# Earlier chunk-1 scan schedule in block 0, and the mixing layer's low-half weight split shared by the vector and Pool engines on per-tile semaphores

A Trainium2 kernel in raw Bass, reviewed for correctness before it was run.

## The reference

~~~python
import numpy as np
import jax
import jax.numpy as jnp
def _softmax(x, axis=-1):
    return jax.nn.softmax(x, axis=axis)
def _gelu(x):
    return jax.nn.gelu(x, approximate=True)
def _silu(x):
    return jax.nn.silu(x)
def _sigmoid(x):
    return jax.nn.sigmoid(x)
def _layernorm(x, axis=-1, eps=1e-05):
    m = jnp.mean(x, axis=axis, keepdims=True)
    v = jnp.var(x, axis=axis, keepdims=True)
    return (x - m) / jnp.sqrt(v + eps)
def _scatter_add(tgt, idx, src, axis=0):
    return tgt.at[idx].add(src)
def _segment_sum(src, seg, n):
    return jax.ops.segment_sum(src, seg, n)
kernel_name = 'mk_adaln_d1_jaxref_r8_0d29f3'
def setup_inputs(seed: int=0):
    np.random.seed(seed)
    _w = jnp.asarray
    def _L0_attn_setup():
        import jax, jax.numpy as jnp
        import numpy as np
        EPS = 1.1920929e-07
        def _rms(x):
            return x * jax.lax.rsqrt(jnp.mean(x * x, axis=-1, keepdims=True) + EPS)
        key = jax.random.key(seed)
        k0, k1, k2, k3 = jax.random.split(key, 4)
        B, S, D, DFF = (4, 256, 256, 1024)
        x = jax.random.normal(k0, (B, S, D), dtype=jnp.float32)
        w_qkv = jax.random.normal(k1, (3 * D, D), dtype=jnp.float32) * 0.02
        w_swiglu = jax.random.normal(k2, (2 * DFF, D), dtype=jnp.float32) * 0.02
        w_out = jax.random.normal(k3, (D, DFF), dtype=jnp.float32) * 0.02
        return {'x': x, 'w_qkv': w_qkv, 'w_swiglu': w_swiglu, 'w_out': w_out}
    _L0_attn_in = _L0_attn_setup()
    def _L0_ffn_setup():
        import jax, jax.numpy as jnp
        import numpy as np
        DIM_IN = 256
        DIM_HIDDEN = 1024
        key = jax.random.key(seed)
        k_x, k_g, k_u, k_d = jax.random.split(key, 4)
        s_in = 1.0 / np.sqrt(DIM_IN)
        s_hid = 1.0 / np.sqrt(DIM_HIDDEN)
        x = jax.random.normal(k_x, (4, 256, DIM_IN), dtype=jnp.float32)
        w_gate = jax.random.uniform(k_g, (DIM_HIDDEN, DIM_IN), jnp.float32, -s_in, s_in)
        w_up = jax.random.uniform(k_u, (DIM_HIDDEN, DIM_IN), jnp.float32, -s_in, s_in)
        w_down = jax.random.uniform(k_d, (DIM_IN, DIM_HIDDEN), jnp.float32, -s_hid, s_hid)
        return {'x': x, 'w_gate': w_gate, 'w_up': w_up, 'w_down': w_down}
    _L0_ffn_in = _L0_ffn_setup()
    _L0_c = _w((lambda *s: np.random.randn(*s).astype(np.float32) * 0.05)(1, 256))
    _L0_wmod = _w((lambda *s: np.random.randn(*s).astype(np.float32) * 0.05)(256, 6 * 256) * 256 ** (-0.5))
    _d = {'L0_attn_x': _L0_attn_in['x'], 'L0_attn_w_qkv': _L0_attn_in['w_qkv'], 'L0_attn_w_swiglu': _L0_attn_in['w_swiglu'], 'L0_attn_w_out': _L0_attn_in['w_out'], 'L0_ffn_w_gate': _L0_ffn_in['w_gate'], 'L0_ffn_w_up': _L0_ffn_in['w_up'], 'L0_ffn_w_down': _L0_ffn_in['w_down'], 'L0_c': _L0_c, 'L0_wmod': _L0_wmod}
    _x0 = _d['L0_attn_x']
    _d['L0_attn_x'] = jax.random.normal(jax.random.fold_in(jax.random.key(seed), 1), (1, 2048, 256), dtype=_x0.dtype)
    del _x0
    return _d
def reference(L0_attn_x, L0_attn_w_qkv, L0_attn_w_swiglu, L0_attn_w_out, L0_ffn_w_gate, L0_ffn_w_up, L0_ffn_w_down, L0_c, L0_wmod):
    def _L0_attn_ref(x, w_qkv, w_swiglu, w_out):
        import jax, jax.numpy as jnp
        import numpy as np
        EPS = 1.1920929e-07
        def _rms(x):
            return x * jax.lax.rsqrt(jnp.mean(x * x, axis=-1, keepdims=True) + EPS)
        qkv = _rms(x) @ w_qkv.T
        q, k, v = jnp.split(qkv, 3, axis=-1)
        q = _rms(q)
        k = _rms(k)
        w = jnp.exp(k)
        kv_cum = jnp.cumsum(w * v, axis=1)
        w_cum = jnp.cumsum(w, axis=1)
        y = jax.nn.sigmoid(q) * (kv_cum / (w_cum + 1e-06))
        uv = y @ w_swiglu.T
        u, g = jnp.split(uv, 2, axis=-1)
        return x + u * jax.nn.silu(g) @ w_out.T
    def _L0_ffn_ref(x, w_gate, w_up, w_down):
        import jax, jax.numpy as jnp
        import numpy as np
        DIM_IN = 256
        DIM_HIDDEN = 1024
        gate = jnp.einsum('bsd,hd->bsh', x, w_gate)
        up = jnp.einsum('bsd,hd->bsh', x, w_up)
        gated = jax.nn.silu(gate) * up
        return jnp.einsum('bsh,dh->bsd', gated, w_down)
    x = L0_attn_x
    mod = (_silu(L0_c) @ L0_wmod).reshape(L0_c.shape[0], 6, 1, -1)
    sa, ca, ga, sb, cb, gb = (mod[:, 0], mod[:, 1], mod[:, 2], mod[:, 3], mod[:, 4], mod[:, 5])
    ga = (2 * (ga >= 0) - 1) * jnp.maximum(jnp.abs(ga), 0.25)
    gb = (2 * (gb >= 0) - 1) * jnp.maximum(jnp.abs(gb), 0.25)
    h = _layernorm(x, axis=-1) * (1 + ca) + sa
    x = x + ga * _L0_attn_ref(h, L0_attn_w_qkv, L0_attn_w_swiglu, L0_attn_w_out)
    h = _layernorm(x, axis=-1) * (1 + cb) + sb
    x = x + gb * _L0_ffn_ref(h, L0_ffn_w_gate, L0_ffn_w_up, L0_ffn_w_down)
    return x
_drawn_inputs = setup_inputs
def setup_inputs(seed=0):
    import zlib
    import numpy as np
    out = dict(_drawn_inputs(seed))
    spreads = {}
    factors = {'L0_attn_w_qkv': 8.0,
     'L0_attn_w_swiglu': 8.0,
     'L0_attn_w_out': 8.0,
     'L0_ffn_w_gate': 8.0,
     'L0_ffn_w_up': 8.0,
     'L0_ffn_w_down': 8.0}
    for name, (base, spread) in spreads.items():
        noise = np.random.default_rng([zlib.crc32(name.encode()), seed]).standard_normal(out[name].shape)
        drawn = base * np.exp(spread * noise) if base else spread * noise
        out[name] = jnp.asarray(drawn.astype(out[name].dtype))
    for name, factor in factors.items():
        out[name] = (out[name] * factor).astype(out[name].dtype)
    return out
~~~

## The kernel before

This version passed the check below.

Parts that the change does not touch are left out, as marked.

~~~python
import concourse.bass as bass
from concourse import mybir
from contextlib import ExitStack
P = 128
S, D, F = 2048, 256, 1024
CH = 512
NC = S // CH
TT = CH // P
KD = D // P
J = F // P
LN_EPS = 1e-05
RMS_EPS = 1.1920929e-07
CUM_EPS = 1e-06
GATE_MIN = 0.25
MIX, FFN = 0, 1
BLOCKS = [(MIX, 0)]
for _c in range(NC - 1):
    BLOCKS += [(MIX, _c + 1), (FFN, _c)]
BLOCKS.append((FFN, NC - 1))
NB = len(BLOCKS)
LN_EXP, SILU = "natural_log_exp_and_others", "silu_and_others"
LAG = 2
HS_SLOTS = LAG + 1
PROJECT_IN = {1: 2, 3: 3}
SCAN_IN = {0: 1, 2: 2, 4: 3}
SCAN_AT = {0: 3, 2: 1, 4: 1}
TRANSIT = [(w, 0) for w in "hkqvs"] + [(w, 1) for w in "hkqvs"]
for _b in range(1, NB + 1):
    _mix = BLOCKS[_b - 1][0] == MIX
    if _b in PROJECT_IN:
        TRANSIT += [("back", _b - 1)] + [(w, PROJECT_IN[_b]) for w in "hkq"]
        TRANSIT += [("x", BLOCKS[_b - 1][1])] * _mix + [("v", PROJECT_IN[_b])]
    else:
        TRANSIT += [("s", SCAN_IN.get(_b))] * (_b in SCAN_IN) + [("back", _b - 1)]
        TRANSIT += [("x", BLOCKS[_b - 1][1])] * _mix
PARTS = "kqv"
def turn(what, which):
    return TRANSIT.index((what, which))
def adaln_kernel(nc, x_d, c_d, wmod_d, wqkv_d, wmix_up_d, wmix_out_d, wffn_up_d, wffn_down_d, out_d):
    f32, f32r = mybir.dt.float32, mybir.dt.float32r
    ACT, ALU = mybir.ActivationFunctionType, mybir.AluOpType
    ctx = ExitStack()
    with ctx:
# ... lines 44 to 55 left out
        def split_pair(name, shape):
            hi = place(name + "_hi", shape, f32r)
            lo = place(name + "_lo", shape, f32r)
            return hi, lo, place(name + "_raw", shape, f32, offset=names[name + "_lo"])
        wqkv_hi, wqkv_lo, wqkv_raw = split_pair("wqkv", [P, 3, KD, D])
        up_hi, up_lo, up_raw, down_hi, down_lo, down_raw = ([None, None] for _ in range(6))
        for layer, name in ((MIX, "mix"), (FFN, "ffn")):
            up_hi[layer], up_lo[layer], up_raw[layer] = split_pair(name + "_up", [P, J, KD, 2, P])
            down_hi[layer], down_lo[layer], down_raw[layer] = split_pair(name + "_down", [P, J, D])
# ... lines 65 to 104 left out
        def pb(name):
            return ctx.enter_context(nc.psum_tensor(name, [P, CH], f32))
# ... lines 107 to 109 left out
        tr_ps = [pb(f"tr_ps{n}") for n in range(2)]
        r_q = sq_q[:, 0, :]
        def k_squares(c):
            return sq_k0 if c == 0 else sq_k
        def sem(name):
            return ctx.enter_context(nc.semaphore(name))
        c_in, wqkv_in = sem("c_in"), sem("wqkv_in")
        wmod_in = [sem(f"wmod_in{n}") for n in range(2)]
        tok_in = [sem(f"tok_in{n}") for n in range(NC)]
        up_in, down_in = ([sem(f"{n}_in{layer}") for layer in (MIX, FFN)] for n in ("up", "down"))
        consts, ident_ok, ones_ok = sem("consts"), sem("ident_ok"), sem("ones_ok")
        silu_c_ok, wide_ok = sem("silu_c_ok"), sem("wide_ok")
        mod_ps_ok, mod_ok, cols_ok = sem("mod_ps_ok"), sem("mod_ok"), sem("cols_ok")
        dve_step, pool_step, act_step = sem("dve_step"), sem("pool_step"), sem("act_step")
        wqkv_hi_ok, wqkv_lo_ok = sem("wqkv_hi_ok"), sem("wqkv_lo_ok")
        w_hi_ok, w_lo_ok = ([sem(f"{n}{layer}") for layer in (MIX, FFN)] for n in ("w_hi_ok", "w_lo_ok"))
        stats_ok, rstd_ok, norm_ok = sem("stats_ok"), sem("rstd_ok"), sem("norm_ok")
        h_ok, h_sum_ok, h_rms_ok, hs_ok = sem("h_ok"), sem("h_sum_ok"), sem("h_rms_ok"), sem("hs_ok")
        resid_ok = sem("resid_ok")
        tr_full = [sem(f"tr_full{n}") for n in range(2)]
        tr_free = [sem(f"tr_free{n}") for n in range(2)]
        h_hi_ok, h_lo_ok = sem("h_hi_ok"), sem("h_lo_ok")
        sq_ok, ss_ok, qkv_ok = sem("sq_ok"), sem("ss_ok"), sem("qkv_ok")
        rk_ok, rq_ok, kn_ok, qn_ok, w_ok, e_ok = (sem(n) for n in ("rk_ok", "rq_ok", "kn_ok", "qn_ok", "w_ok", "e_ok"))
        den_ok, ln_ok, guess_ok = sem("den_ok"), sem("ln_ok"), sem("guess_ok")
        y_ok, y_hi_ok, y_lo_ok = (sem(n) for n in ("y_ok", "y_hi_ok", "y_lo_ok"))
        gate_full, up_full, silu_ok, hid_ok, hid_hi_ok, hid_lo_ok, down_done = (
            sem(n) for n in ("gate_full", "up_full", "silu_ok", "hid_ok", "hid_hi_ok", "hid_lo_ok", "down_done"))
        out_taken, x2_ok, stats2_ok, rstd2_ok = sem("out_taken"), sem("x2_ok"), sem("stats2_ok"), sem("rstd2_ok")
        x2_fm_ok, x2_hi_ok, x2_lo_ok = sem("x2_fm_ok"), sem("x2_hi_ok"), sem("x2_lo_ok")
        final_ok, stored = sem("final_ok"), sem("stored")
        def sums_of_squares(engine, wait_ge, link, c):
            for n, (what, sq) in enumerate((("k", k_squares(c)), ("q", sq_q))):
                for f in range(KD):
                    wait_ge(tr_free[f], turn(what, c) + 1)
                if c >= 1:
                    wait_ge(tr_full[n], turn("s", c - 1) + 1)
                link(engine.tensor_tensor(sq[:, 0, :], sq[:, 0, :], sq[:, 1, :], ALU.add))
                link(engine.tensor_scalar(ss_hi[:, n, :], sq[:, 0, :], 1.0, 0.0, ALU.mult, ALU.add))
                engine.tensor_tensor(ss_lo[:, n, :], sq[:, 0, :], ss_hi[:, n, :].bitcast(f32), ALU.subtract).then_inc(ss_ok, 1)
        def y_low(engine, wait_ge, c):
            if c >= 1:
                wait_ge(up_full, J * (BLOCKS.index((MIX, c - 1)) + 1))
            for f in range(KD):
                wait_ge(y_hi_ok, KD * c + f + 1)
                engine.tensor_tensor(y_lo[:, f, :], v_fm[:, f, :], y_hi[:, f, :].bitcast(f32), ALU.subtract).then_inc(y_lo_ok, 1)
        block = ctx.enter_context(nc.Block())
        @block.sync
        def _(sp):
            sp.dma_start(c_sb[:, :], c_d).then_inc(c_in, 16)
            sp.dma_start(wmod[:, :, 0:2 * D], wmod_d[:, :, 0:2 * D]).then_inc(wmod_in[0], 16)
            tok_v = x_d.rearrange("a (c t p) d -> p (a c) t d", p=P, t=TT)
            sp.dma_start(tok[:, 0], tok_v[:, 0]).then_inc(tok_in[0], 16)
            sp.dma_start(wqkv_raw[:, :, :, :], wqkv_d).then_inc(wqkv_in, 16)
            sp.dma_start(wmod[:, :, 2 * D:6 * D], wmod_d[:, :, 2 * D:6 * D]).then_inc(wmod_in[1], 16)
            sp.dma_start(tok[:, 1], tok_v[:, 1]).then_inc(tok_in[1], 16)
            half = J // 2
            for n in range(2):
                sp.dma_start(up_raw[MIX][:, n * half:(n + 1) * half], wmix_up_d[:, n * half:(n + 1) * half]).then_inc(up_in[MIX], 16)
            sp.dma_start(down_raw[MIX][:, :, :], wmix_out_d).then_inc(down_in[MIX], 16)
            for n in range(2):
                sp.dma_start(up_raw[FFN][:, n * half:(n + 1) * half], wffn_up_d[:, n * half:(n + 1) * half]).then_inc(up_in[FFN], 16)
            sp.dma_start(down_raw[FFN][:, :, :], wffn_down_d).then_inc(down_in[FFN], 16)
            for c in range(2, NC):
                sp.dma_start(tok[:, c], tok_v[:, c]).then_inc(tok_in[c], 16)
            out_v = out_d.rearrange("a (c t p) d -> p (a c) t d", p=P, t=TT)
            for c in range(NC):
                for f in range(2):
                    sp.wait_ge(tr_free[f], turn("back", BLOCKS.index((FFN, c))) + 1)
                    sp.dma_start(out_v[:, c, 2 * f:2 * f + 2], tok[:, c, 2 * f:2 * f + 2]).then_inc(stored, 16)
            sp.wait_ge(stored, 16 * 2 * NC)
        @block.tensor
        def _(pe):
            def modulation():
                pe.wait_ge(wide_ok, KD)
                pe.wait_ge(wmod_in[0], 16)
                for k in range(KD):
                    last = nc.tensor.matmul(gate_ps[0][:, :], silu_c_wide[:, k, :], wmod[:, k, 0:2 * D], start=k == 0, stop=k == KD - 1)
                last.then_inc(mod_ps_ok, 1)
            def modulation_gate():
                pe.wait_ge(wmod_in[1], 16)
                for k in range(KD):
                    last = nc.tensor.matmul(gate_ps[1][:, 0:D], silu_c_wide[:, k, :], wmod[:, k, 2 * D:3 * D], start=k == 0, stop=k == KD - 1)
# ... lines 193 to 201 left out
            def transit_transpose(what, which, src):
                n = turn(what, which)
                for f in range(KD):
                    if n >= 1:
                        pe.wait_ge(tr_free[f], n)
                    for t in range(TT):
                        last = nc.tensor.transpose(tr_ps[f][:, t * P:(t + 1) * P], src[:, t, f * P:(f + 1) * P], ident[:, :])
                    last.then_inc(tr_full[f], 1)
            def transit_h(c):
                pe.wait_ge(hs_ok, c + 1)
                transit_transpose("h", c, hs_tok)
            def transit_x(c):
                pe.wait_ge(x2_ok, c + 1)
                transit_transpose("x", c, x2_tok)
            def transit_back(b):
                n = turn("back", b)
                pe.wait_ge(out_taken, KD * (b + 1))
                for g in range(2):
                    pe.wait_ge(tr_free[g], n)
                    for u in range(2):
                        for f in range(KD):
# ... lines 223 to 225 left out
                    last.then_inc(tr_full[g], 1)
            def project(what, c):
                part = PARTS.index(what)
                n = turn(what, c)
                if what == "k":
                    for f in range(KD):
                        pe.wait_ge(tr_free[f], turn("h", c) + 1)
                if c == 0:
                    pe.wait_ge(wqkv_lo_ok, part + 1)
                for f in range(KD):
                    pe.wait_ge(tr_free[f], n)
                    cols_f = slice(f * P, (f + 1) * P)
                    for k in range(KD):
# ... lines 239 to 241 left out
                    last.then_inc(tr_full[f], 1)
            def sums(c):
                n = turn("s", c)
                for f in range(2):
                    pe.wait_ge(ss_ok, 2 * c + f + 1)
                    pe.wait_ge(tr_free[f], n)
                    nc.tensor.matmul(tr_ps[f][:, :], ones_r[:, :], ss_hi[:, f, :], start=True, stop=False)
                    nc.tensor.matmul(tr_ps[f][:, :], ones_r[:, :], ss_lo[:, f, :], start=False, stop=True).then_inc(tr_full[f], 1)
            def hidden_tile(t):
                b, j = divmod(t, J)
                layer, c = BLOCKS[b]
                src_hi, src_lo = (y_hi, y_lo) if layer == MIX else (x2_hi, x2_lo)
                if j == 0:
                    pe.wait_ge(y_lo_ok if layer == MIX else x2_lo_ok, KD * (c + 1))
                if c == 0:
                    pe.wait_ge(w_lo_ok[layer], 2 * j + 1)
                hi, lo = up_hi[layer], up_lo[layer]
                for which, bank, taken, full in ((1, gate_ps[t % 2], silu_ok, gate_full), (0, up_ps[t % 2], hid_ok, up_full)):
                    if t >= 2:
                        pe.wait_ge(taken, t - 1)
                    for k in range(KD):
                        nc.tensor.matmul(bank[:, :], hi[:, j, k, which, :], src_hi[:, k, :], start=k == 0, stop=False)
                        nc.tensor.matmul(bank[:, :], hi[:, j, k, which, :], src_lo[:, k, :], start=False, stop=False)
                        last = nc.tensor.matmul(bank[:, :], lo[:, j, k, which, :], src_hi[:, k, :], start=False, stop=k == KD - 1)
                    last.then_inc(full, 1)
            def down_tile(t):
                b, j = divmod(t, J)
                layer, c = BLOCKS[b]
                pe.wait_ge(hid_lo_ok, t + 1)
                if c == 0:
                    pe.wait_ge(w_lo_ok[layer], 2 * j + 2)
                if j == 0 and b >= 1:
                    pe.wait_ge(out_taken, KD * b)
                hi, lo = down_hi[layer], down_lo[layer]
                s = t % HS_SLOTS
                for f in range(KD):
                    cols_f = slice(f * P, (f + 1) * P)
                    nc.tensor.matmul(out_ps[f][:, :], hi[:, j, cols_f], hid_hi[:, s, :], start=j == 0, stop=False)
                    nc.tensor.matmul(out_ps[f][:, :], hi[:, j, cols_f], hid_lo[:, s, :], start=False, stop=False)
                    last = nc.tensor.matmul(out_ps[f][:, :], lo[:, j, cols_f], hid_hi[:, s, :], start=False, stop=j == J - 1)
                last.then_inc(down_done, 1)
            modulation()
            pe.wait_ge(ident_ok, 1)
            transit_h(0)
            modulation_gate()
            for what in "kqv":
                project(what, 0)
            pe.wait_ge(ones_ok, 1)
            sums(0)
            modulation_columns()
            pe.wait_ge(cols_ok, 1)
            for t in range(NB * J):
                b, j = divmod(t, J)
                hidden_tile(t)
                if t >= LAG:
                    down_tile(t - LAG)
                if b == 0:
                    if j == 0:
                        transit_h(1)
                    if 1 <= j < 4:
                        project("kqv"[j - 1], 1)
                    if j == 3:
                        sums(1)
                elif b in PROJECT_IN:
                    c = PROJECT_IN[b]
                    if j == 2:
                        transit_back(b - 1)
                    if j == 3:
                        transit_h(c)
                    if j in (4, 5):
                        project("kq"[j - 4], c)
                    if j == 6 and BLOCKS[b - 1][0] == MIX:
                        transit_x(BLOCKS[b - 1][1])
                    if j == 7:
                        project("v", c)
                elif b in SCAN_IN:
                    if j == 0:
# ... lines 319 to 321 left out
                    if j == 7:
                        transit_x(BLOCKS[b - 1][1])
                else:
                    if j == 2:
                        transit_back(b - 1)
                    if j == 6 and BLOCKS[b - 1][0] == MIX:
                        transit_x(BLOCKS[b - 1][1])
            for t in range(NB * J - LAG, NB * J):
# ... lines 330 to 332 left out
        def _(act):
            def take_h(c):
                n = turn("h", c)
                for f in range(KD):
                    act.wait_ge(tr_full[f], n + 1)
                    nc.scalar.activation(h_hi[:, f, :], tr_ps[f][:, :], ACT.Copy).then_inc(h_hi_ok, 1)
            def take_squares(what, c):
                dst, sq = (q_fm, sq_q) if what == "q" else (k_fm, k_squares(c))
                n = turn(what, c)
# ... lines 342 to 379 left out
            def y_high(c):
                if c >= 1:
                    act.wait_ge(up_full, J * (BLOCKS.index((MIX, c - 1)) + 1))
                for f in range(KD):
                    act.wait_ge(y_ok, KD * c + f + 1)
# ... lines 385 to 402 left out
            def take_x(c):
# ... lines 404 to 408 left out
                if c >= 1:
                    act.wait_ge(up_full, J * (BLOCKS.index((FFN, c - 1)) + 1))
                for f in range(KD):
                    act.wait_ge(tr_free[f], n + 1)
                    nc.scalar.activation(x2_hi[:, f, :], x2_fm[:, f, :], ACT.Copy).then_inc(x2_hi_ok, 1)
            def split_hi(layer, j):
                nc.scalar.activation(up_hi[layer][:, j], up_raw[layer][:, j], ACT.Copy).then_inc(w_hi_ok[layer], 1)
                nc.scalar.activation(down_hi[layer][:, j], down_raw[layer][:, j], ACT.Copy).then_inc(w_hi_ok[layer], 1)
            def silu_tile(t):
                act.wait_ge(gate_full, t + 1)
# ... lines 419 to 434 left out
            take_h(0)
            take_squares("k", 0)
            take_squares("q", 0)
            take_v(0)
            rms_factors(0)
            exp_k(0)
            exp_q(0)
            act.wait_ge(up_in[MIX], 32)
            act.wait_ge(down_in[MIX], 16)
            for j in range(J // 2):
                split_hi(MIX, j)
            recip_guess(0)
            nc.scalar.preload_act_table_set(SILU)
            y_high(0)
            h_squares(1)
            for j in range(J // 2, J):
                split_hi(MIX, j)
            act.wait_ge(cols_ok, 1)
            for t in range(NB * J + 1):
                b, j = divmod(t, J)
                if t < NB * J:
                    silu_tile(t)
                if t >= 1:
                    hi_tile(t - 1)
                if b == NB:
                    break
                if b == 0:
                    if j == 0:
                        take_h(1)
                    if j in (1, 2):
                        take_squares("kq"[j - 1], 1)
                    if j == 3:
                        take_v(1)
                if b in SCAN_IN:
                    if j == SCAN_AT[b]:
                        nc.scalar.preload_act_table_set(LN_EXP)
                        rms_factors(SCAN_IN[b])
                    if j == SCAN_AT[b] + 1:
                        nc.scalar.preload_act_table_set(LN_EXP)
                        exp_k(SCAN_IN[b])
                        exp_q(SCAN_IN[b])
                    if j == SCAN_AT[b] + 3:
                        nc.scalar.preload_act_table_set(LN_EXP)
                        recip_guess(SCAN_IN[b])
                    if j in (SCAN_AT[b], SCAN_AT[b] + 1, SCAN_AT[b] + 3):
                        nc.scalar.preload_act_table_set(SILU)
                    if j == (7 if b == 0 else 6):
                        y_high(SCAN_IN[b])
                if b == 0:
                    continue
                if j == 0 and b - 1 in SCAN_IN and b >= 2:
                    take_x(BLOCKS[b - 2][1])
                if j == 1:
                    take_out(b - 1)
                if b == 1:
                    if j == 0:
                        act.wait_ge(up_in[FFN], 32)
                        act.wait_ge(down_in[FFN], 16)
                    split_hi(FFN, j)
                if b in PROJECT_IN:
                    c = PROJECT_IN[b]
                    if j == 2:
# ... lines 497 to 499 left out
                    if j in (4, 5):
                        take_squares("kq"[j - 4], c)
                    if j == 7:
                        take_v(c)
                if b not in SCAN_IN and j == 6 and BLOCKS[b - 1][0] == MIX:
                    take_x(BLOCKS[b - 1][1])
            take_out(NB - 1)
        @block.vector
        def _(dve):
            steps = [0]
            def link(ins):
                steps[0] += 1
                ins.then_inc(dve_step, 1)
                dve.wait_ge(dve_step, steps[0])
            def token_stats(src, st, mv, done):
                for t in range(TT):
# ... lines 516 to 520 left out
            def normalise(dst, src, mv, rs, rs_ok, n, done):
                dve.wait_ge(rs_ok, n)
                for t in range(TT):
                    last = nc.vector.tensor_scalar(dst[:, t, :], src[:, t, :], mv[:, t, 0:1], rs[:, t:t + 1], ALU.subtract, ALU.mult)
                last.then_inc(done, 1)
            def ln1_stats(c):
                dve.wait_ge(tok_in[c], 16)
                token_stats(tok[:, c], stats, mean_var, stats_ok)
            def ln1_normalise(c):
                dve.wait_ge(resid_ok, c)
                if c >= 2:
                    dve.wait_ge(kn_ok, KD * c)
                normalise(h_tok, tok[:, c], mean_var, rstd, rstd_ok, c + 1, norm_ok)
            def take_h(c):
                for f in range(KD):
                    dve.wait_ge(h_hi_ok, KD * c + f + 1)
                    nc.vector.tensor_tensor(h_lo[:, f, :], tr_ps[f][:, :], h_hi[:, f, :].bitcast(f32), ALU.subtract).then_inc(tr_free[f], 1)
            def k_norm(c):
                dve.wait_ge(rk_ok, c + 1)
                r_k = k_squares(c)[:, 0, :]
                for f in range(KD):
                    nc.vector.tensor_tensor(k_fm[:, f, :], k_fm[:, f, :], r_k, ALU.mult).then_inc(kn_ok, 1)
            def scan(c, f):
                dve.wait_ge(w_ok, KD * c + f + 1)
                link(nc.vector.tensor_tensor(v_fm[:, f, :], v_fm[:, f, :], k_fm[:, f, :], ALU.mult))
                link(nc.vector.tensor_tensor_scan(k_fm[:, f, :], one_col[:, :].to_broadcast([P, CH]), k_fm[:, f, :],
# ... lines 547 to 551 left out
            def denominator(c, f):
                dve.wait_ge(e_ok, KD * c + f + 1)
                nc.vector.scalar_tensor_tensor(out=q_fm[:, f, :], in0=q_fm[:, f, :], scalar=1.0, in1=k_fm[:, f, :],
                                               op0=ALU.add, op1=ALU.mult).then_inc(den_ok, 1)
            def reciprocal(c, f):
                dve.wait_ge(guess_ok, KD * c + f + 1)
                link(nc.vector.tensor_tensor(q_fm[:, f, :], q_fm[:, f, :], k_fm[:, f, :], ALU.mult))
                link(nc.vector.scalar_tensor_tensor(out=q_fm[:, f, :], in0=q_fm[:, f, :], scalar=-2.0, in1=k_fm[:, f, :],
# ... lines 560 to 562 left out
            def take_back(b):
                layer, c = BLOCKS[b]
                n = turn("back", b)
                if layer == MIX:
                    dve.wait_ge(resid_ok, c + 1)
                for g in range(2):
                    dve.wait_ge(tr_full[g], n + 1)
                    rows = tok[:, c, 2 * g:2 * g + 2, :].rearrange("p t d -> p (t d)")
                    nc.vector.tensor_tensor(rows, tr_ps[g][:, :], rows, ALU.add).then_inc(tr_free[g], 1)
                if layer == FFN:
                    return
                for g in range(2):
                    dve.wait_ge(tr_free[g], n + 1)
                token_stats(tok[:, c], stats2, mean_var2, stats2_ok)
                if c >= 1:
                    for f in range(KD):
                        dve.wait_ge(tr_full[f], turn("x", c - 1) + 1)
                normalise(x2_tok, tok[:, c], mean_var2, rstd2, rstd2_ok, c + 1, x2_ok)
            def take_x(c):
                for f in range(KD):
                    dve.wait_ge(x2_hi_ok, KD * c + f + 1)
                    nc.vector.tensor_tensor(x2_lo[:, f, :], x2_fm[:, f, :], x2_hi[:, f, :].bitcast(f32), ALU.subtract).then_inc(x2_lo_ok, 1)
            def mul_tile(t):
                dve.wait_ge(silu_ok, t + 1)
                dve.wait_ge(up_full, t + 1)
                nc.vector.tensor_tensor(hid[:, t % 2, :], up_ps[t % 2][:, :], hid[:, t % 2, :], ALU.mult).then_inc(hid_ok, 1)
            def lo_tile(t):
                dve.wait_ge(hid_hi_ok, t + 1)
                s = t % HS_SLOTS
                nc.vector.tensor_tensor(hid_lo[:, s, :], hid[:, t % 2, :], hid_hi[:, s, :].bitcast(f32), ALU.subtract).then_inc(hid_lo_ok, 1)
            nc.vector.memset(one_col[:, :], 1.0)
            nc.vector.memset(eps_col[:, :], RMS_EPS)
# ... lines 595 to 598 left out
            nc.vector.memset(minus_half[:, :], -0.5).then_inc(consts, 1)
            dve.wait_ge(silu_c_ok, 1)
            for k in range(KD):
                nc.vector.tensor_scalar(silu_c_wide[:, k, :], ones[:, :], silu_c[:, k:k + 1], None, ALU.mult).then_inc(wide_ok, 1)
            dve.wait_ge(tok_in[0], 16)
            token_stats(tok[:, 0], stats, mean_var, stats_ok)
            dve.wait_ge(mod_ps_ok, 1)
            nc.vector.tensor_copy(mod_shift[:, :], gate_ps[0][:, 0:D])
            link(nc.vector.tensor_scalar(mod_scale[:, :], gate_ps[0][:, D:2 * D], 1.0, None, ALU.add))
            normalise(h_tok, tok[:, 0], mean_var, rstd, rstd_ok, 1, norm_ok)
            dve.wait_ge(norm_ok, 1)
            wide = mod_scale[:, :].unsqueeze(1).to_broadcast([P, TT, D])
            link(nc.vector.tensor_tensor(h_tok[:, :, :], h_tok[:, :, :], wide, ALU.mult))
            wide = mod_shift[:, :].unsqueeze(1).to_broadcast([P, TT, D])
            nc.vector.tensor_tensor(h_tok[:, :, :], h_tok[:, :, :], wide, ALU.add).then_inc(h_ok, 1)
            dve.wait_ge(h_rms_ok, 1)
            for t in range(TT):
                last = nc.vector.tensor_scalar(hs_tok[:, t, :], h_tok[:, t, :], h_rms[:, t:t + 1], None, ALU.mult)
            last.then_inc(hs_ok, 1)
            for part in range(3):
                dve.wait_ge(wqkv_hi_ok, part + 1)
                nc.vector.tensor_tensor(wqkv_lo[:, part], wqkv_raw[:, part], wqkv_hi[:, part].bitcast(f32), ALU.subtract).then_inc(wqkv_lo_ok, 1)
            take_h(0)
            def gate_of(dst, src, tmp):
# ... lines 623 to 625 left out
                return nc.vector.scalar_tensor_tensor(out=dst, in0=tmp, scalar=-1.0, in1=dst, op0=ALU.add, op1=ALU.mult)
            dve.wait_ge(mod_ps_ok, 2)
            gate_of(gate_tok[:, :], gate_ps[1][:, 0:D], out_fm[:, 0, 0:D]).then_inc(mod_ok, 1)
            ln1_stats(1)
            sums_of_squares(nc.vector, dve.wait_ge, link, 0)
            ln1_normalise(1)
            k_norm(0)
            for f in range(KD):
                scan(0, f)
                denominator(0, f)
            dve.wait_ge(mod_ps_ok, 3)
            col_ps = up_ps[0][:, 0:6 * KD].rearrange("p (m f) -> p m f", f=KD)
            link(gate_of(cols[:, 2, :], col_ps[:, 2, :], col_t[:, 0, :]))
# ... lines 639 to 641 left out
            for f in range(KD):
                reciprocal(0, f)
            y_low(nc.vector, dve.wait_ge, 0)
            for t in range(NB * J + 1):
                b, j = divmod(t, J)
                if t < NB * J:
                    mul_tile(t)
                if t >= 1:
                    lo_tile(t - 1)
                if b == NB:
                    break
                if b in SCAN_IN:
                    c = SCAN_IN[b]
                    if b == 0 and j == 0:
                        take_h(c)
                    if b == 0 and j == 2:
                        sums_of_squares(nc.vector, dve.wait_ge, link, c)
                    if j == SCAN_AT[b]:
                        k_norm(c)
                    for f in range(KD):
                        if j == SCAN_AT[b] + 1 + f:
                            scan(c, f)
                            denominator(c, f)
                        if j == SCAN_AT[b] + 3:
                            reciprocal(c, f)
                if b == 0:
                    continue
                if j == 0 and b - 1 in SCAN_IN and b >= 2:
                    take_x(BLOCKS[b - 2][1])
                if b in PROJECT_IN:
                    if j == 0:
                        ln1_stats(PROJECT_IN[b])
                        ln1_normalise(PROJECT_IN[b])
                    if j == 3:
                        take_h(PROJECT_IN[b])
                if j == (6 if b in SCAN_IN else 2):
                    take_back(b - 1)
                if b not in SCAN_IN and j == 6 and BLOCKS[b - 1][0] == MIX:
                    take_x(BLOCKS[b - 1][1])
            take_back(NB - 1)
        @block.gpsimd
        def _(pool):
            steps = [0]
            def link(ins):
                steps[0] += 1
                ins.then_inc(pool_step, 1)
                pool.wait_ge(pool_step, steps[0])
            def power_of(dst, src, by, plus, done):
                link(nc.gpsimd.tensor_scalar(dst, src, by, plus, ALU.mult, ALU.add))
                nc.gpsimd.tensor_tensor(dst, dst, minus_half[:, :], ALU.pow).then_inc(done, 1)
            def token_rstd(c):
                pool.wait_ge(stats_ok, c + 1)
                power_of(rstd[:, :], mean_var[:, :, 1], 1.0, LN_EPS, rstd_ok)
            def token_rstd2(c):
                pool.wait_ge(stats2_ok, c + 1)
                power_of(rstd2[:, :], mean_var2[:, :, 1], 1.0, LN_EPS, rstd2_ok)
            def token_rms(c):
                pool.wait_ge(h_sum_ok, c + 1)
                power_of(h_rms[:, :], h_sum[:, :], 1.0 / D, RMS_EPS, h_rms_ok)
            def modulate(c):
                pool.wait_ge(norm_ok, c + 1)
                wide = mod_scale[:, :].unsqueeze(1).to_broadcast([P, TT, D])
                link(nc.gpsimd.tensor_tensor(h_tok[:, :, :], h_tok[:, :, :], wide, ALU.mult))
                wide = mod_shift[:, :].unsqueeze(1).to_broadcast([P, TT, D])
                nc.gpsimd.tensor_tensor(h_tok[:, :, :], h_tok[:, :, :], wide, ALU.add).then_inc(h_ok, 1)
            def scale_by_rms(c):
                pool.wait_ge(h_rms_ok, c + 1)
                for t in range(TT):
                    last = nc.gpsimd.tensor_scalar(hs_tok[:, t, :], h_tok[:, t, :], h_rms[:, t:t + 1], 0.0, ALU.mult, ALU.add)
                last.then_inc(hs_ok, 1)
            def residual(c):
                pool.wait_ge(mod_ok, 1)
                pool.wait_ge(hs_ok, c + 1)
                wide = gate_tok[:, :].unsqueeze(1).to_broadcast([P, TT, D])
                link(nc.gpsimd.tensor_tensor(h_tok[:, :, :], h_tok[:, :, :], wide, ALU.mult))
                nc.gpsimd.tensor_tensor(tok[:, c], tok[:, c], h_tok[:, :, :], ALU.add).then_inc(resid_ok, 1)
            def q_norm(c):
                pool.wait_ge(rq_ok, c + 1)
                for f in range(KD):
                    nc.gpsimd.tensor_tensor(q_fm[:, f, :], q_fm[:, f, :], r_q, ALU.mult).then_inc(qn_ok, 1)
            def split_lo(layer, j):
                pool.wait_ge(w_hi_ok[layer], 2 * j + 2)
                for hi, lo, raw in ((up_hi, up_lo, up_raw), (down_hi, down_lo, down_raw)):
                    nc.gpsimd.tensor_tensor(lo[layer][:, j], raw[layer][:, j], hi[layer][:, j].bitcast(f32), ALU.subtract).then_inc(w_lo_ok[layer], 1)
            link(nc.gpsimd.memset(ident[:, :], 0.0))
            nc.gpsimd.affine_select(out=ident[:, :], in_=ident[:, :], compare_op=ALU.not_equal, fill=1.0, base=0,
                                    pattern=[[-1, P]], channel_multiplier=1).then_inc(ident_ok, 1)
            pool.wait_ge(consts, 1)
            token_rstd(0)
            token_rms(0)
            residual(0)
            token_rstd(1)
            q_norm(0)
            for j in range(2):
                split_lo(MIX, j)
            modulate(1)
            split_lo(MIX, 2)
            token_rms(1)
            scale_by_rms(1)
            for j in range(3, J):
                split_lo(MIX, j)
            residual(1)
            for b in range(NB):
                if b in PROJECT_IN:
                    c = PROJECT_IN[b]
                    token_rstd(c)
                    modulate(c)
                    token_rms(c)
                    scale_by_rms(c)
                    if BLOCKS[b - 1][0] == MIX:
                        token_rstd2(BLOCKS[b - 1][1])
                    residual(c)
                    if b == 1:
                        for j in range(4):
                            split_lo(FFN, j)
                    sums_of_squares(nc.gpsimd, pool.wait_ge, link, c)
                    if b == 1:
                        for j in range(4, J):
                            split_lo(FFN, j)
                elif b in SCAN_IN:
                    q_norm(SCAN_IN[b])
                    y_low(nc.gpsimd, pool.wait_ge, SCAN_IN[b])
                if b not in PROJECT_IN and b >= 1 and BLOCKS[b - 1][0] == MIX:
                    token_rstd2(BLOCKS[b - 1][1])
def kernel(L0_attn_x, L0_attn_w_qkv, L0_attn_w_swiglu, L0_attn_w_out, L0_ffn_w_gate, L0_ffn_w_up, L0_ffn_w_down, L0_c, L0_wmod):
    import numpy as np
    import concourse.bacc as bacc
    from concourse.bass_utils import run_bass_kernel_spmd
    def lay(a, shape, order):
        return np.ascontiguousarray(np.asarray(a).reshape(shape).transpose(order))
    arrays = {
        "x": np.ascontiguousarray(L0_attn_x),
        "c": lay(L0_c, (KD, P), (1, 0)),
        "wmod": lay(L0_wmod, (KD, P, 6 * D), (1, 0, 2)),
# ... lines 776 to 783 left out
    ins = [nc.dram_tensor(n, a.shape, f32, kind="ExternalInput").ap() for n, a in arrays.items()]
    out = nc.dram_tensor("out", (1, S, D), f32, kind="ExternalOutput").ap()
# ... lines 786 to 788 left out
~~~

## The change

The change takes work off Pool and moves the second chunk's q and v projections and its scan one trip earlier in block 0. The vector engine now makes the low halves of mixing-weight tiles 4 to 7 inside the first four trips, while Pool keeps tiles 0 to 3 and all FFN tiles. Two engines now produce these halves, so `w_lo_ok` becomes one semaphore per layer and tile. The q and v projections, sums of squares, scan and `y_high` move together, the scan and `y_high` tied to `SCAN_AT`.

~~~diff
--- before.py
+++ after.py
@@ -22,9 +22,9 @@
 LAG = 2
 HS_SLOTS = LAG + 1
 PROJECT_IN = {1: 2, 3: 3}
 SCAN_IN = {0: 1, 2: 2, 4: 3}
-SCAN_AT = {0: 3, 2: 1, 4: 1}
+SCAN_AT = {0: 2, 2: 1, 4: 1}
 TRANSIT = [(w, 0) for w in "hkqvs"] + [(w, 1) for w in "hkqvs"]
 for _b in range(1, NB + 1):
     _mix = BLOCKS[_b - 1][0] == MIX
     if _b in PROJECT_IN:
@@ -121,9 +121,10 @@
         silu_c_ok, wide_ok = sem("silu_c_ok"), sem("wide_ok")
         mod_ps_ok, mod_ok, cols_ok = sem("mod_ps_ok"), sem("mod_ok"), sem("cols_ok")
         dve_step, pool_step, act_step = sem("dve_step"), sem("pool_step"), sem("act_step")
         wqkv_hi_ok, wqkv_lo_ok = sem("wqkv_hi_ok"), sem("wqkv_lo_ok")
-        w_hi_ok, w_lo_ok = ([sem(f"{n}{layer}") for layer in (MIX, FFN)] for n in ("w_hi_ok", "w_lo_ok"))
+        w_hi_ok = [sem(f"w_hi_ok{layer}") for layer in (MIX, FFN)]
+        w_lo_ok = [[sem(f"w_lo_ok{layer}_{j}") for j in range(J)] for layer in (MIX, FFN)]
         stats_ok, rstd_ok, norm_ok = sem("stats_ok"), sem("rstd_ok"), sem("norm_ok")
         h_ok, h_sum_ok, h_rms_ok, hs_ok = sem("h_ok"), sem("h_sum_ok"), sem("h_rms_ok"), sem("hs_ok")
         resid_ok = sem("resid_ok")
         tr_full = [sem(f"tr_full{n}") for n in range(2)]
@@ -146,8 +147,12 @@
                     wait_ge(tr_full[n], turn("s", c - 1) + 1)
                 link(engine.tensor_tensor(sq[:, 0, :], sq[:, 0, :], sq[:, 1, :], ALU.add))
                 link(engine.tensor_scalar(ss_hi[:, n, :], sq[:, 0, :], 1.0, 0.0, ALU.mult, ALU.add))
                 engine.tensor_tensor(ss_lo[:, n, :], sq[:, 0, :], ss_hi[:, n, :].bitcast(f32), ALU.subtract).then_inc(ss_ok, 1)
+        def split_lo(engine, wait_ge, layer, j):
+            wait_ge(w_hi_ok[layer], 2 * j + 2)
+            for hi, lo, raw in ((up_hi, up_lo, up_raw), (down_hi, down_lo, down_raw)):
+                engine.tensor_tensor(lo[layer][:, j], raw[layer][:, j], hi[layer][:, j].bitcast(f32), ALU.subtract).then_inc(w_lo_ok[layer][j], 1)
         def y_low(engine, wait_ge, c):
             if c >= 1:
                 wait_ge(up_full, J * (BLOCKS.index((MIX, c - 1)) + 1))
             for f in range(KD):
@@ -253,9 +258,9 @@
                 src_hi, src_lo = (y_hi, y_lo) if layer == MIX else (x2_hi, x2_lo)
                 if j == 0:
                     pe.wait_ge(y_lo_ok if layer == MIX else x2_lo_ok, KD * (c + 1))
                 if c == 0:
-                    pe.wait_ge(w_lo_ok[layer], 2 * j + 1)
+                    pe.wait_ge(w_lo_ok[layer][j], 1)
                 hi, lo = up_hi[layer], up_lo[layer]
                 for which, bank, taken, full in ((1, gate_ps[t % 2], silu_ok, gate_full), (0, up_ps[t % 2], hid_ok, up_full)):
                     if t >= 2:
                         pe.wait_ge(taken, t - 1)
@@ -268,9 +273,9 @@
                 b, j = divmod(t, J)
                 layer, c = BLOCKS[b]
                 pe.wait_ge(hid_lo_ok, t + 1)
                 if c == 0:
-                    pe.wait_ge(w_lo_ok[layer], 2 * j + 2)
+                    pe.wait_ge(w_lo_ok[layer][j], 2)
                 if j == 0 and b >= 1:
                     pe.wait_ge(out_taken, KD * b)
                 hi, lo = down_hi[layer], down_lo[layer]
                 s = t % HS_SLOTS
@@ -297,11 +302,13 @@
                     down_tile(t - LAG)
                 if b == 0:
                     if j == 0:
                         transit_h(1)
-                    if 1 <= j < 4:
-                        project("kqv"[j - 1], 1)
-                    if j == 3:
+                    if j == 1:
+                        project("k", 1)
+                        project("q", 1)
+                    if j == 2:
+                        project("v", 1)
                         sums(1)
                 elif b in PROJECT_IN:
                     c = PROJECT_IN[b]
                     if j == 2:
@@ -460,11 +467,12 @@
                     break
                 if b == 0:
                     if j == 0:
                         take_h(1)
-                    if j in (1, 2):
-                        take_squares("kq"[j - 1], 1)
-                    if j == 3:
+                    if j == 1:
+                        take_squares("k", 1)
+                        take_squares("q", 1)
+                    if j == 2:
                         take_v(1)
                 if b in SCAN_IN:
                     if j == SCAN_AT[b]:
                         nc.scalar.preload_act_table_set(LN_EXP)
@@ -477,9 +485,9 @@
                         nc.scalar.preload_act_table_set(LN_EXP)
                         recip_guess(SCAN_IN[b])
                     if j in (SCAN_AT[b], SCAN_AT[b] + 1, SCAN_AT[b] + 3):
                         nc.scalar.preload_act_table_set(SILU)
-                    if j == (7 if b == 0 else 6):
+                    if j == SCAN_AT[b] + 4:
                         y_high(SCAN_IN[b])
                 if b == 0:
                     continue
                 if j == 0 and b - 1 in SCAN_IN and b >= 2:
@@ -653,9 +661,9 @@
                 if b in SCAN_IN:
                     c = SCAN_IN[b]
                     if b == 0 and j == 0:
                         take_h(c)
-                    if b == 0 and j == 2:
+                    if b == 0 and j == 1:
                         sums_of_squares(nc.vector, dve.wait_ge, link, c)
                     if j == SCAN_AT[b]:
                         k_norm(c)
                     for f in range(KD):
@@ -664,8 +672,10 @@
                             denominator(c, f)
                         if j == SCAN_AT[b] + 3:
                             reciprocal(c, f)
                 if b == 0:
+                    if j < 4:
+                        split_lo(nc.vector, dve.wait_ge, MIX, j + 4)
                     continue
                 if j == 0 and b - 1 in SCAN_IN and b >= 2:
                     take_x(BLOCKS[b - 2][1])
                 if b in PROJECT_IN:
@@ -718,12 +728,8 @@
             def q_norm(c):
                 pool.wait_ge(rq_ok, c + 1)
                 for f in range(KD):
                     nc.gpsimd.tensor_tensor(q_fm[:, f, :], q_fm[:, f, :], r_q, ALU.mult).then_inc(qn_ok, 1)
-            def split_lo(layer, j):
-                pool.wait_ge(w_hi_ok[layer], 2 * j + 2)
-                for hi, lo, raw in ((up_hi, up_lo, up_raw), (down_hi, down_lo, down_raw)):
-                    nc.gpsimd.tensor_tensor(lo[layer][:, j], raw[layer][:, j], hi[layer][:, j].bitcast(f32), ALU.subtract).then_inc(w_lo_ok[layer], 1)
             link(nc.gpsimd.memset(ident[:, :], 0.0))
             nc.gpsimd.affine_select(out=ident[:, :], in_=ident[:, :], compare_op=ALU.not_equal, fill=1.0, base=0,
                                     pattern=[[-1, P]], channel_multiplier=1).then_inc(ident_ok, 1)
             pool.wait_ge(consts, 1)
@@ -731,16 +737,15 @@
             token_rms(0)
             residual(0)
             token_rstd(1)
             q_norm(0)
-            for j in range(2):
-                split_lo(MIX, j)
+            split_lo(nc.gpsimd, pool.wait_ge, MIX, 0)
             modulate(1)
-            split_lo(MIX, 2)
+            split_lo(nc.gpsimd, pool.wait_ge, MIX, 1)
+            split_lo(nc.gpsimd, pool.wait_ge, MIX, 2)
             token_rms(1)
             scale_by_rms(1)
-            for j in range(3, J):
-                split_lo(MIX, j)
+            split_lo(nc.gpsimd, pool.wait_ge, MIX, 3)
             residual(1)
             for b in range(NB):
                 if b in PROJECT_IN:
                     c = PROJECT_IN[b]
@@ -752,13 +757,13 @@
                         token_rstd2(BLOCKS[b - 1][1])
                     residual(c)
                     if b == 1:
                         for j in range(4):
-                            split_lo(FFN, j)
+                            split_lo(nc.gpsimd, pool.wait_ge, FFN, j)
                     sums_of_squares(nc.gpsimd, pool.wait_ge, link, c)
                     if b == 1:
                         for j in range(4, J):
-                            split_lo(FFN, j)
+                            split_lo(nc.gpsimd, pool.wait_ge, FFN, j)
                 elif b in SCAN_IN:
                     q_norm(SCAN_IN[b])
                     y_low(nc.gpsimd, pool.wait_ge, SCAN_IN[b])
                 if b not in PROJECT_IN and b >= 1 and BLOCKS[b - 1][0] == MIX:
~~~

## The check

The check is the build for the chip, then a run in the instruction-level simulator with its race detector on. The run must end, and the outputs must be finite and agree with the reference within bounds. The ways it can end:

A. it passes
B. a data race: two accesses to the same memory (SBUF, PSUM or DRAM) that nothing orders, a PSUM bank conflict among them
C. a semaphore race: a wait that different increments can meet, or an increment or clear that is not ordered with a wait and can change what the wait sees
D. deadlock or hang: instructions wait on each other for ever, whether the build finds the cycle, the simulator stops, or the run times out
E. NaN or inf turns up in an output or on the way
F. wrong values: finite, but they differ from the reference by more than the check allows
G. a read of memory that was never written or still holds another tile's data, or an access out of bounds
H. the build refuses the kernel: no space, an operand or instruction that the hardware rules do not allow, or a check of the builder such as low-precision accumulation
I. the chip stops the program with an error

## The review, before the run

**Weight split semaphores.** One cumulative `w_lo_ok[layer]` with two producers could be ambiguous, if a count can be reached by the wrong producer's increments. It is now one semaphore per `(layer, j)`, and each `j` has one producing engine: Pool for MIX 0–3 and FFN 0–7, DVE for MIX 4–7.
- Each semaphore gets two in-order increments, up then down. `hidden_tile` waits for 1 and `down_tile` for 2.
- The count rises from 74 to 88, below 256.
- Every tile is split once: Pool calls 0, 1, 2, 3, and DVE calls `j + 4` for j = 0..3, before the `continue`.

**Split data.** `raw` shares its bytes with `lo`, so ACT must finish both high copies before the in-place subtract. `wait_ge(w_hi_ok[layer], 2 * j + 2)` gives that to either engine. ACT issues all eight MIX `split_hi` calls before its loop, so DVE's waits for 10, 12, 14 and 16 need nothing from later trips. DVE already does the same subtract for `wqkv_lo`.

**PE against DVE.** `hidden_tile(4..7)` need DVE trips 0..3. DVE trip j needs PE only up to trip j, so there is no cycle.

**Block 0, trip 1.**
- PE runs `project("k", 1)` and then `project("q", 1)`. The second needs the tr banks freed by ACT's `take_squares("k", 1)` in the same trip.
- ACT first needs `gate_full` 2, and `hid_ok` 1 from DVE trip 0.
- DVE runs `mul_tile(1)` and `lo_tile(0)`, then waits for the k and q squares. `down_tile(0)` needs only that `lo_tile(0)`.

**Trip 2.**
- PE's `sums(1)` waits for `ss_ok` 3 and 4 (DVE trip 1) and for the banks freed by `take_v(1)` (ACT trip 2, before `rms_factors(1)`).
- `k_norm(1)` then gets `rk_ok` 2.
- The bank order is still h, k, q, v, s, as in `TRANSIT`.

**Trips 3 to 5.**
- `exp_k(1)` needs `kn_ok` from DVE trip 2. `exp_q(1)` needs Pool's `q_norm(1)`, which follows Pool's shorter prelude and depends on nothing later.
- Denominators come in DVE trips 3 and 4. The guess (ACT) and the reciprocal (DVE) come in trip 5.

**`y_high(1)`, the place that deserves the least trust.** It now sits at ACT trip 6 but waits for `up_full >= 8`, which is tile 7, a tile ahead of ACT.
- `hidden_tile(7)` needs `silu_ok` 6, `hid_ok` 6 and `w_lo_ok[MIX][7]` 1.
- `silu_tile(5)` was in ACT trip 5, `mul_tile(5)` opens DVE trip 5, and the split was in DVE trip 3.
- Before it, `down_tile(4)` needs `hid_lo_ok` 5. That is DVE trip 5's `lo_tile(4)`, fed by ACT trip 5's `hi_tile(4)`.
- Nothing needs `silu_tile(7)`, so ACT stalls but is released. The wait also protects `y_hi` from being overwritten while tiles 0–7 read it.

**Blocks 2 and 4.** `y_high` moves from j = 6 to j = 5. The reciprocal is at j = 4, and `up_full` 16 and 32 have already passed. Safe.

**Reused buffers.**
- `sq_q`: `q_norm(0)` finished before `exp_q(0)`, so ACT has already seen it.
- `q_fm` and `k_fm`: ACT saw `y_ok` in `y_high(0)`.
- `v_fm`: `y_low(0)` reaches ACT through `y_lo_ok`, PE and `gate_full`.
- `ss_hi` and `ss_lo`: `tr_full[n]` for `("s", 0)` is waited on.
- `sq_k` probably shares memory with `h_tok`, as the `kn_ok` wait in `ln1_normalise` suggests. Its first chunk-1 write stays in trip 1, so any wait on `resid_ok` in unseen lines still serves. `residual(1)` now comes sooner.

**Tables and numerics.** The LN_EXP/SILU loads move with their functions. The arithmetic is unchanged, and moving the subtract to DVE keeps it fp32.

**PSUM.** No bank gains a reader or writer. The tr banks keep their full/free handshake.

**Residual risk.** This lies in buffer overlays and in waits within lines left out.

A 0.91, B 0.03, C 0.01, D 0.02, E 0.003, F 0.01, G 0.005, H 0.01, I 0.002
Forecast: A.

## The result

The version passed the check.

## Why

The pass shows that the run ended, that the race detector found nothing it rejects, and that the outputs agreed. The reasons below come from the code. The slips named are not run.

**One semaphore, one producer.** Two engines now split the mixing weights. `w_lo_ok = [[sem(f"w_lo_ok{layer}_{j}") for j in range(J)] for layer in (MIX, FFN)]` gives each tile its own count. Pool raises MIX 0 to 3. The vector engine raises 4 to 7 through `split_lo(nc.vector, dve.wait_ge, MIX, j + 4)`. Each semaphore rises twice, up half then down half, matching the waits for 1 and 2.

With the old single count, `hidden_tile(3)` would wait for 2·3+1 = 7. Pool's tiles 0 to 2 give 6 and the vector engine's tile 4 can give the seventh. Pool's tile 3 comes after `scale_by_rms(1)`, and no wait printed here would order it before that matmul.

**The in-place subtract.** The raw tile shares its bytes with the low half. `wait_ge(w_hi_ok[layer], 2 * j + 2)` holds either engine until ACT has copied both halves of tile j. ACT issues all eight MIX copies before its main loop, so this wait needs nothing from a later trip.

**Splits ahead of use.** The vector engine splits tile j+4 in trip j, while PE needs it in trip j+4. If tile 4 were instead split in trip 4 after `mul_tile(4)`, that call would wait for `up_full` 5. `hidden_tile(4)` posts that count and would itself be waiting for the split: a deadlock.

**Two projections in trip 1.** On PE the order is `hidden_tile(1)`, `project("k", 1)`, `project("q", 1)`. On ACT it is `silu_tile(1)`, `hi_tile(0)`, then the k and q squares. The q projection waits for banks that ACT releases in the same trip, and what ACT needs first comes earlier on the other engines.

`sums(1)` needs `take_v(1)`, which follows `silu_tile(2)` on ACT and so needs `hidden_tile(2)`. PE runs `sums(1)` in trip 2, after that tile. In trip 1 it would stand before `hidden_tile(2)` and hang.

**`y_high(1)`.** At `j == SCAN_AT[b] + 4` ACT waits in trip 6 for `up_full` 8.
- `hidden_tile(7)` needs `silu_ok` 6 and `hid_ok` 6: `silu_tile(5)` and `mul_tile(5)`, both issued in trip 5.
- `down_tile(4)` stands before it on PE and needs `lo_tile(4)`, fed by `hi_tile(4)`, also in trip 5.

So the wait is met while ACT stands still. At ACT trip 4 it would hang, since `silu_tile(5)` would lie behind it. The same wait keeps `y_hi` intact until tiles 0 to 7 have read it.

**Blocks 2 and 4.** `y_high` moves from j = 6 to j = 5. The reciprocal is at j = 4, and `up_full` 16 and 32 belong to finished blocks.

**Not settled.** The buffer layout and several ACT routines are in the lines left out. Any waits there that guard `sq_k` and `sq_q` cannot be read here. Only the pass vouches for them. No timing is shown, so nothing says whether the change made the kernel faster.

## On a chip

A simulator pass leaves the time gained open. The Trainium skill, page "SBUF — State Buffer", says that a vector instruction with two SBUF inputs contends with a Pool instruction that reads SBUF, so splits moved to the vector engine may block Pool's work or be blocked by it. No chip run is shown.

## The review in hindsight

The forecast was right. Two steps decided it. The first gave each tile's semaphore exactly one producer with two increments. The second worked out `y_high(1)` with numbers instead of trusting the new index: the review saw that `up_full >= 8` lies a tile ahead of ACT, and traced `silu_ok` 6, `hid_ok` 6 and `hid_lo_ok` 5 back to trip 5.

Two small gaps remain. "`down_tile(0)` needs only that `lo_tile(0)`" leaves out `pe.wait_ge(w_lo_ok[layer][j], 2)`. This is harmless: Pool's split of tile 0 precedes `scale_by_rms(1)`, whose result `transit_h(1)` needs in trip 0.

The `sq_q` line states as fact that ACT saw `q_norm(0)` finish before `exp_q(0)`. The body of `exp_q` is left out, so that belonged with the residual risk, where the review put overlays and unseen waits.

## What to carry to other kernels

When work that fed a cumulative semaphore is divided between two engines, check whether a count can be reached by the wrong producer's increments; here one semaphore per tile removes the question. When a step moves to an earlier trip, list what each wait needs and find the trip in which each engine issues it: a wait for a later tile can be met only if everything that tile needs from the waiting engine, directly or through another engine, comes before the wait on that engine. Check too that a helper's work is placed before the wait that depends on it.
